# A change to a kernel

A Trainium2 kernel in raw Bass. Each change is traced through the code before it is run; then its result is given, and at the end why.

## The inputs

The reference program's inputs, by name, type and shape:

~~~text
x: float32 [1, 256, 512]
ctx_2048: float32 [1, 4096, 512]
L0_xattn_wq: float32 [512, 512]
L0_xattn_bq: float32 [512]
L0_xattn_wkv: float32 [1024, 512]
L0_xattn_bkv: float32 [1024]
L0_xattn_wp: float32 [512, 512]
L0_xattn_bp: float32 [512]
L0_attn_weight_qkv: float32 [3072, 512]
L0_attn_weight_proj: float32 [512, 2048]
L0_ffn_w_gate_up: float32 [4096, 512]
L0_ffn_w_down: float32 [512, 2048]
~~~

## The kernel

This version passes the check below. Parts that the changes do not touch are left out, as marked.

~~~python
from contextlib import ExitStack
import numpy as np
import concourse.bass as bass
from concourse import mybir
F32 = mybir.dt.float32
F32R = mybir.dt.float32r
BF16 = mybir.dt.bfloat16
ALU = mybir.AluOpType
ACT = mybir.ActivationFunctionType
AX = mybir.AxisListType
P = 128
N = 256
NT = N // P
D = 512
KT = D // P
M = 4096
# ... lines 17 to 38 left out
CTX0 = 2
NCTX = M // D
SK = CTX0 + NCTX
# ... lines 42 to 48 left out
        self.eng, self.sem, self.base, self.n, self.start = eng, sem, 0, 0, 0
# ... lines 50 to 58 left out
def positive(value):
    return not isinstance(value, int) or value > 0
# ... lines 61 to 63 left out
def perceiver(nc, x_in, stream, wq_in, wp_in, bias_cols, bias_rows, out):
    with ExitStack() as ctx:
        def sem(name):
            return ctx.enter_context(nc.semaphore(name))
# ... lines 68 to 81 left out
        swp_row = sb("swp_row", [P, D], F32)
        wp_t = sb("wp_t", [P, KT, D], BF16)
# ... lines 84 to 103 left out
        with ExitStack() as ab:
            v_all = sb("v_all", [P, H, MT, DH], F32, ab)
            with ExitStack() as prep:
                w_raw = sb("w_raw", [P, 2, D], F32, prep)
                w_q = [sb(f"w_q{i}", [P, KT, D], BF16, prep) for i in range(2)]
                wq_t = sb("wq_t", [P, KT, D], BF16, prep)
                ones = sb("ones", [P, P], F32, prep)
                diag = sb("diag", [P, KT, P], F32, prep)
                sx_row = sb("sx_row", [P, N], F32, prep)
                in_q = sb("in_q", [P, NT, D], BF16, prep)
# ... lines 114 to 116 left out
                wq_s = sb("wq_s", [P, KT], F32, prep)
                wp_s = sb("wp_s", [P, KT], F32, prep)
            k_stack = [sb("k_stack0", [P, M], F32R, ab)]
# ... lines 120 to 147 left out
                mask_r = sb("mask_r", [P, P], F32R, c)
                ident_r = sb("ident_r", [P, P], F32R, c)
                kt_h = sb("kt_h", [P, NKV, N], F32R, c)
                kt_l = sb("kt_l", [P, NKV, N], F32R, c)
                vs_h = sb("vs_h", [P, NT, NKV * HD], F32R, c)
                vs_l = sb("vs_l", [P, NT, NKV * HD], F32R, c)
                vg_h = sb("vg_h", [P, NT, HD], F32R, c)
                vg_l = sb("vg_l", [P, NT, HD], F32R, c)
                qt_h = sb("qt_h", [P, QPG, N], F32R, c)
                qt_l = sb("qt_l", [P, QPG, N], F32R, c)
                probs = sb("probs", [P, 2, BLOCKS * P], F32, c)
                pt_h = sb("pt_h", [P, 2, BLOCKS * P], F32R, c)
                pt_l = sb("pt_l", [P, 2, BLOCKS * P], F32R, c)
                ot_h = sb("ot_h", [P, QPG, N], F32R, c)
                ot_l = sb("ot_l", [P, QPG, N], F32R, c)
            with ExitStack() as d:
                gate = sb("gate", [P, 2, D], F32, d)
                hid = sb("hid", [P, 2, D], F32, d)
                ht_h = sb("ht_h", [P, KT, N], F32R, d)
                ht_l = sb("ht_l", [P, KT, N], F32R, d)
        ps = ctx.enter_context(nc.psum_tensor("ps", [P, 8, 512], F32))
        def bank(i):
            return ps[:, i, :]
# ... lines 171 to 177 stand in the diff
        h_ready, l_ready = sem("h_ready"), sem("l_ready")
        piece_loaded = [sem(f"piece_loaded{kt}") for kt in range(KT)]
        piece_wh, piece_h, piece_l = sem("piece_wh"), sem("piece_h"), sem("piece_l")
        wv_loaded = [sem("wv_loaded0"), sem("wv_loaded1")]
        half_h, half_l = sem("half_h"), sem("half_l")
# ... lines 183 to 189 stand in the diff
        quant_ready, tr_done, tr_evac = sem("quant_ready"), sem("tr_done"), sem("tr_evac")
        diag_ready, row_done, row_evac = sem("diag_ready"), sem("row_done"), sem("row_evac")
        q_done, qh_ready, ql_ready = sem("q_done"), sem("qh_ready"), sem("ql_ready")
        q_stored = sem("q_stored")
        v_done, v_evac = sem("v_done"), sem("v_evac")
        k_done, kh_evac, kl_evac = sem("k_done"), sem("kh_evac"), sem("kl_evac")
        k_stored = [sem(f"k_stored{g}") for g in range(KT)]
        ks_loaded = [[sem(f"ks_loaded{i}_{half}") for half in range(2)] for i in range(2)]
        qm_loaded = [sem(f"qm_loaded{i}") for i in range(2)]
        qs_loaded = [sem(f"qs_loaded{i}") for i in range(2)]
        k0_loaded = sem("k0_loaded")
        ones_set = sem("ones_set")
        vh_loaded = [sem(f"vh_loaded{i}") for i in range(2)]
        sums_done, sums_used = sem("sums_done"), sem("sums_used")
        max_done, max_read = sem("max_done"), sem("max_read")
        negm_ready, mrow_done, mrow_ready = sem("negm_ready"), sem("mrow_done"), sem("mrow_ready")
        s_done, exp_done, pv_done = sem("s_done"), sem("exp_done"), sem("pv_done")
        ot_evac, merge_done, o_done = sem("ot_evac"), sem("merge_done"), sem("o_done")
        proj_done = sem("proj_done")
        xhat_ready, xt_done, xth_ready, xtl_ready = sem("xhat_ready"), sem("xt_done"), sem("xth_ready"), sem("xtl_ready")
        mask_ready = sem("mask_ready")
        lin_done, linh_ready, linl_ready = sem("lin_done"), sem("linh_ready"), sem("linl_ready")
# ... lines 212 to 223 left out
        def uses(s):
            return sum(slot(r) == slot(s) for r in range(CTX0 + 1, s + 1))
        def load(sp, s, which):
            sp.dma_start(f_ring[which][:], stream[s]).then_inc(f_loaded[which], 16)
        def high(act, s, which, loads):
            act.wait_ge(f_loaded[which], 16 * loads)
            nc.scalar.copy(h_ring[which][:], f_ring[which][:]).then_inc(h_ready, 1)
        def low(dve, s, which):
            dve.wait_ge(h_ready, s + 1)
            nc.vector.tensor_tensor(l_ring[which][:], f_ring[which][:], h_ring[which][:].bitcast(F32),
                                    ALU.subtract).then_inc(l_ready, 1)
        def seen_keys(st):
            return slice(st * P, st * P + (st + 1) * P)
        def key_bank(c, g):
            return bank(g if isinstance(c, int) and c == 0 else g % 2)
        def value_bank(c, mt):
            return bank((4 if isinstance(c, int) and c == 0 else 2) + mt % 2)
# ... lines 241 to 283 left out
        def token_bank(t, together):
            at = bank(4 if together else 4 + t).bitcast(BF16).rearrange("p (k n) -> p k n", n=P)
            return at[:, KT * t:KT * (t + 1), :] if together else at[:, 0:KT, :]
        def transpose_tokens(t, tok_q):
            to = token_bank(t, tok_q is in_q)
            for kt in range(KT):
                last = nc.tensor.transpose(to[:, kt, :], tok_q[:, t, kt * P:(kt + 1) * P], ident_b[:])
# ... lines 291 to 297 left out
        def is_last(g):
            return isinstance(g, int) and g == NKV - 1
        def is_last_unit(u):
            return isinstance(u, int) and u == FF_UNITS - 1
        def needs_third(u):
            return not isinstance(u, int) or u + 2 < FF_UNITS
        @block.sync
        def _(sp):
            for kt in range(KT):
                sp.dma_start(wkv_raw[:, 0, kt, :], stream[0][:, kt, :]).then_inc(piece_loaded[kt], 16)
                sp.dma_start(f_ring[0][:, kt, :], stream[CTX0][:, kt, :]).then_inc(piece_loaded[kt], 16)
            for half in range(2):
                sp.dma_start(half_of(wkv_raw[:, 1], half), half_of(stream[1], half)).then_inc(wv_loaded[half], 16)
            load(sp, CTX0 + 1, 1)
            sp.wait_ge(l_ready, CTX0)
            load(sp, CTX0 + 2, 0)
# ... lines 314 to 323 left out
            def load_q(to, done, h):
                for r, src in enumerate((qh_dram, qh_dram, ql_dram)):
                    sp.dma_start(to[r * DH:(r + 1) * DH, :].bitcast(F32), src[bass.ts(h, DH), :]).then_inc(done, 16)
            def load_k(p, h, half):
                at = slice(half * M // 2, (half + 1) * M // 2)
                for r, src in enumerate((kh_dram, kl_dram, kh_dram)):
                    sp.dma_start(k_stack[p][r * DH:(r + 1) * DH, at].bitcast(F32),
                                 src[bass.ts(h, DH), at]).then_inc(ks_loaded[p][half], 16)
# ... lines 332 to 336 left out
            def context_chunk(i, k):
                c = 2 * i + k
                last = isinstance(i, int) and c == NCTX - 1
                if k == 0 and not (isinstance(i, int) and i == 0):
                    load_k0(i - 1)
                for g in range(KT):
                    if k == 1 and g == 0 and not (isinstance(i, int) and i == 0):
                        sp.wait_ge(k0_loaded, 48 * i)
                    sp.wait_ge(kh_evac, 4 * c + g + 1)
                    sp.dma_start(kh_dram[g * P:(g + 1) * P, bass.ts(c, D)],
                                 kh_buf[:, g, :].bitcast(F32)).then_inc(k_stored[g], 16)
                    sp.wait_ge(kl_evac, 4 * c + g + 1)
                    sp.dma_start(kl_dram[g * P:(g + 1) * P, bass.ts(c, D)],
                                 kl_buf[:, g, :].bitcast(F32)).then_inc(k_stored[g], 16)
                    if isinstance(i, int) and c == 1 and g < 2:
                        load_wp(g)
                    if last and g == 0:
                        load_k0(NCTX // 2 - 1)
                    if g == 1:
                        sp.wait_ge(l_ready, c + 4)
                        load(sp, c + 5, 1 - k)
            context_chunk(0, 0)
            context_chunk(0, 1)
            store_q()
            sp.wait_ge(q_stored, 32 * KT)
            load_q(q_max[0], qm_loaded[0], 0)
            load_q(q_stack[0], qs_loaded[0], 0)
            with sp.Fori(1, NCTX // 2 - 1) as i:
                context_chunk(i, 0)
                context_chunk(i, 1)
            context_chunk(NCTX // 2 - 1, 0)
            load_q(q_max[1], qm_loaded[1], 1)
            context_chunk(NCTX // 2 - 1, 1)
            for half in range(2):
                load_k(1, 1, half)
            for g in range(KT):
                sp.wait_ge(k_stored[g], 32 * NCTX)
            load_q(q_stack[1], qs_loaded[1], 1)
            def load_v(p, h):
                sp.dma_start(v_head[p][:], v_all[:, h, :, :]).then_inc(vh_loaded[p], 16)
            sp.wait_ge(v_evac, MT)
            for h in range(2):
                load_v(h, h)
            def load_head_after(h, p):
                if not (isinstance(h, int) and h == 0):
                    sp.wait_ge(pv_done, 8 * h)
                    load_v(1 - p, h + 1)
                sp.wait_ge(max_done, 16 * h + 16)
                load_q(q_max[p], qm_loaded[p], h + 2)
                for half in range(2):
# ... lines 387 to 390 left out
            with sp.Fori(0, H // 2 - 2) as i:
# ... lines 392 to 398 left out
            with sp.Fori(0, (FF0 - SK) // 2 - 2) as i:
                for k in range(2):
                    sp.wait_ge(l_ready, 2 * i + SK + 3 + k)
                    load(sp, 2 * i + SK + 4 + k, k)
            sp.wait_ge(o_done, NT * H)
            load(sp, FF0, 2)
            for s in (FF0 + 1, FF0 + 2):
                sp.wait_ge(l_ready, s - 2)
                load(sp, s, slot(s))
            with sp.Fori(1, FF_UNITS) as u:
                for k, which in enumerate((2, 0, 1)):
                    sp.wait_ge(l_ready, 3 * u + FF0 + k - 2)
                    load(sp, 3 * u + FF0 + k, which)
            for t in range(NT):
                sp.wait_ge(down_added, t + 1)
                sp.dma_start(out[t * P:(t + 1) * P, :], x_cur[:, t, :]).then_inc(out_stored, 16)
            sp.wait_ge(out_stored, 16 * NT)
        @block.gpsimd
        def _(pool):
            order = Order(pool, pool_order)
            def inverse_roots(nth):
                for t in range(NT):
                    pool.wait_ge(var_ready, NT * nth + t + 1)
                    nc.gpsimd.tensor_tensor(rstd[:, t:t + 1], var_eps[:, t:t + 1], minus_half[:, t:t + 1],
                                            ALU.pow).then_inc(rstd_ready, 1)
# ... lines 424 to 430 stand in the diff
            nc.gpsimd.memset(ones_col[:], 1.0).then_inc(ones_set, 1)
            inverse_roots(0)
            pool.wait_ge(ql_ready, KT)
            pool.wait_ge(ones_set, 1)
            nc.gpsimd.memset(k_stack[0][SPLIT_ROWS:P, :].bitcast(F32), 1.0).then_inc(ones_set, 1)
            pool.wait_ge(k_done, KT * NCTX)
            pool.wait_ge(ones_set, 2)
            nc.gpsimd.memset(k_stack[1][SPLIT_ROWS:P, :].bitcast(F32), 1.0).then_inc(ones_set, 1)
            def sum_chunks(h, p):
                for n, c in enumerate(SUM_CHUNKS[1:]):
                    pool.wait_ge(exp_done, 8 * h + c + 1)
                    if n == 0:
                        wait(pool, sums_used, h - 1)
                    else:
                        pool.wait_ge(sums_done, NSUMS * h + n)
                    nc.gpsimd.tensor_tensor(p_sum[:, p, :], p_ring[:, 0, :] if n == 0 else p_sum[:, p, :],
                                            p_ring[:, c % 4, :], ALU.add).then_inc(sums_done, 1)
            for g in range(KT):
                pool.wait_ge(k_stored[g], 32 * NCTX)
            for h in range(2):
                sum_chunks(h, h)
            with pool.Fori(1, H // 2 - 1) as i:
                sum_chunks(2 * i, 0)
                sum_chunks(2 * i + 1, 1)
            sum_chunks(H - 2, 0)
            pool.wait_ge(o_done, NT * H)
            order.step(nc.gpsimd.memset(mask[:], 0.0))
            nc.gpsimd.affine_select(out=mask[:], in_=mask[:], compare_op=ALU.is_ge, fill=MASKED, base=0,
# ... lines 459 to 470 left out
            with pool.Fori(0, NKV - 1) as g:
# ... lines 472 to 477 left out
        def _(act):
            for kt in range(KT):
                act.wait_ge(piece_loaded[kt], 32)
                to_h = nc.scalar.copy(h_ring[0][:, kt, :], f_ring[0][:, kt, :])
# ... lines 482 to 484 left out
                    to_h.then_inc(h_ready, 2)
            act.dma_start(biases[:], bias_cols).then_inc(biases_loaded, 16)
            act.dma_start(x_cur[:], x_in.rearrange("(t p) d -> p t d", p=P)).then_inc(x_loaded, 16)
            for half in range(2):
                act.dma_start((o_all, w_raw)[half][:], wq_in.rearrange("(o p) i -> p o i", p=P)[
                    :, 2 * half:2 * half + 2, :]).then_inc(w_loaded[half], 16)
            act.dma_start(bv_row[:], bias_rows[:, 0:D]).then_inc(rows_loaded, 16)
            act.dma_start(bp_row[:], bias_rows[:, D:2 * D]).then_inc(rows_loaded, 16)
            for half in range(2):
                act.wait_ge(wv_loaded[half], 16)
                nc.scalar.copy(half_of(wkv_h[1], half), half_of(wkv_raw[:, 1], half)).then_inc(
                    h_ready if half else half_h, 1)
            act.wait_ge(biases_loaded, 16)
            def evacuate_tokens(transposed_before, tok_t):
                for t in range(NT):
                    act.wait_ge(tr_done, transposed_before + (NT if tok_t is in_t else t + 1))
                    nc.scalar.copy(tok_t[:, :, t * P:(t + 1) * P], token_bank(t, tok_t is in_t)).then_inc(tr_evac, 1)
            def evacuate_transposed(count, banks, to):
                act.wait_ge(tr_done, count)
                for i, b in enumerate(banks):
                    per = KT // len(banks)
                    nc.scalar.copy(to[:, per * i:per * (i + 1), :].rearrange("p k n -> p (k n)"),
# ... lines 507 to 514 stand in the diff
                    act.wait_ge(k_done, 4 * c + g + 1)
                    wait(act, k_stored[g], 32 * c)
                    nc.scalar.activation(kh_buf[:, g, :], key_bank(c, g), ACT.Identity,
                                         bias=biases[:, KT + g:KT + g + 1]).then_inc(kh_evac, 1)
                if first:
                    high(act, CTX0 + 1, 1, 1)
                if second:
# ... lines 522 to 540 stand in the diff
                act.wait_ge(sums_used, h + 1)
                nc.scalar.copy(o_t[:], bank(7)).then_inc(ot_evac, 1)
            def maximum_row(h, p):
                act.wait_ge(mrow_done, h + 1)
                nc.scalar.copy(q_stack[p][SPLIT_ROWS:SPLIT_ROWS + MAX_ROWS, :], maximum_row_bank()).then_inc(mrow_ready, 1)
            def exponentials(h, first=False):
                for c in range(CHUNKS):
                    if c == 2 and not first:
                        evacuate_output(h - 1)
                    act.wait_ge(s_done, 8 * h + c + 1)
                    wait(act, pv_done, 8 * h + c - 3)
                    summed = SUMS_BEFORE[c]
                    if summed is not None:
                        wait(act, sums_done, NSUMS * h + summed)
                    nc.scalar.activation(p_ring[:, c % 4, :], ps[:, 2 * (c % 2):2 * (c % 2) + 2, :].rearrange(
                        "p b n -> p (b n)"), ACT.Exp, scale=XSCALE).then_inc(exp_done, 1)
            maximum_row(0, 0)
            exponentials(0, first=True)
            maximum_row(1, 1)
            with act.Fori(0, H // 2 - 1) as i:
                exponentials(2 * i + 1)
                maximum_row(2 * i + 2, 0)
                exponentials(2 * i + 2)
# ... lines 564 to 567 left out
            high(act, SV, 1, uses(SV))
            def normalized_high(nth):
                for u in range(2):
                    act.wait_ge(xt_done, 2 * nth + u + 1)
                    nc.scalar.copy(xt_h[:, 2 * u:2 * u + 2, :].rearrange("p k n -> p (k n)"),
# ... lines 573 to 576 left out
            for u in range(2):
                act.wait_ge(lin_done, 1 + u)
                nc.scalar.copy(flat(kt_h[:, 2 * u:2 * u + 2, :]), bank(4 + u)).then_inc(linh_ready, 1)
            high(act, SQ0, 0, uses(SQ0))
            for t in range(NT):
                act.wait_ge(lin_done, 3 + t)
                nc.scalar.copy(vs_h[:, t, :], bank(4 + t)).then_inc(linh_ready, 1)
            high(act, SQ0 + 1, 1, uses(SQ0 + 1))
# ... lines 585 to 602 left out
            def group(g):
                first, more = isinstance(g, int) and g == 0, not is_last(g)
                def transposed_high(j):
                    act.wait_ge(pt_done, 4 * g + j + 1)
                    wait(act, av_done, 4 * g + j - 1)
                    nc.scalar.copy(pt_h[:, j % 2, :], bank(2)[:, 0:BLOCKS * P]).then_inc(pth_ready, 1)
                def output_high(j):
                    act.wait_ge(av_done, 4 * g + j + 1)
                    nc.scalar.copy(ot_h[:, j, :], bank(3)[:, 0:N]).then_inc(oth_ready, 1)
                def half_high(w, half):
                    if half == 0:
                        act.wait_ge(f_loaded[w], 16 * (g + SQ0 // 2 + w))
                    at = slice(half * KT // 2, (half + 1) * KT // 2)
                    ins = nc.scalar.copy(h_ring[w][:, at, :], f_ring[w][:, at, :])
# ... lines 617 to 646 left out
                else:
                    high(act, FF0, 2, uses(FF0))
# ... lines 649 to 658 left out
                else:
                    high(act, FF0 + 1, 0, uses(FF0 + 1))
# ... lines 661 to 665 left out
            with act.Fori(1, NKV - 1) as g:
# ... lines 667 to 669 left out
            high(act, FF0 + 2, 1, uses(FF0 + 2))
# ... lines 671 to 675 left out
            def hidden_high(u, v):
# ... lines 677 to 679 left out
                nc.scalar.copy(flat(ht_h[:, 2 * v:2 * v + 2, :]), hid[:, v, :]).then_inc(hth_ready, 1)
            def unit(u):
                silu(u, 1)
                hidden_high(u, 1)
                if not is_last_unit(u):
                    act.wait_ge(gu_done, 4 * u + 4)
                    high(act, 3 * u + FF0 + 4, 0, u + uses(FF0 + 1) + 1)
                    silu(u + 1, 0)
                    act.wait_ge(gu_done, 4 * u + 6)
                    high(act, 3 * u + FF0 + 5, 1, u + uses(FF0 + 2) + 1)
                    hidden_high(u + 1, 0)
                    if needs_third(u):
                        high(act, 3 * u + FF0 + 6, 2, u + 3)
            silu(0, 0)
            hidden_high(0, 0)
            act.wait_ge(gu_done, 2)
            high(act, FF0 + 3, 2, 2)
            unit(0)
            with act.Fori(1, FF_UNITS - 2) as u:
                unit(u)
            unit(FF_UNITS - 2)
            unit(FF_UNITS - 1)
# ... lines 702 to 707 stand in the diff
                dve.wait_ge(piece_wh, kt + 1)
                nc.vector.tensor_tensor(wkv_l[0][:, kt, :], wkv_raw[:, 0, kt, :], wkv_h[0][:, kt, :].bitcast(F32),
                                        ALU.subtract).then_inc(piece_l if kt < KT - 1 else l_ready, 1)
                wait_piece(dve, kt, piece_h, h_ready, 1)
                nc.vector.tensor_tensor(l_ring[0][:, kt, :], f_ring[0][:, kt, :], h_ring[0][:, kt, :].bitcast(F32),
                                        ALU.subtract).then_inc(piece_l if kt < KT - 1 else l_ready, 1)
            for half in range(2):
                dve.wait_ge(h_ready if half else half_h, CTX0 + 1 if half else 1)
                nc.vector.tensor_tensor(half_of(wkv_l[1], half), half_of(wkv_raw[:, 1], half),
                                        half_of(wkv_h[1], half).bitcast(F32),
                                        ALU.subtract).then_inc(l_ready if half else half_l, 1)
            dve.wait_ge(biases_loaded, 16)
            def quantize_weight_half(nth, scales, between=None):
                half = nth % 2
                raw = (o_all, w_raw)[half]
                dve.wait_ge(w_loaded[half], 16 * (nth // 2 + 1))
                quantize(order, raw[:], w_amax[:, 0:2], scales[:, 2 * half:2 * half + 2], w_inv[:, 0:2], 2, between)
# ... lines 725 to 731 stand in the diff
            def weight_row():
                dve.wait_ge(row_done, 1)
                for o in range(KT):
# ... lines 735 to 746 stand in the diff
                    dve.wait_ge(qh_ready, g + 1)
                    nc.vector.scalar_tensor_tensor(out=ql_buf[:, g, :].bitcast(F32R), in0=q_f, scalar=biases[:, g:g + 1],
                                                   in1=qh_buf[:, g, :], op0=ALU.add,
                                                   op1=ALU.subtract).then_inc(ql_ready, 1)
                    dve.wait_ge(ql_ready, g + 1)
            def k_low(c, g):
                dve.wait_ge(kh_evac, 4 * c + g + 1)
                nc.vector.scalar_tensor_tensor(out=kl_buf[:, g, :], in0=key_bank(c, g),
                                               scalar=biases[:, KT + g:KT + g + 1],
                                               in1=kh_buf[:, g, :].bitcast(F32), op0=ALU.add,
                                               op1=ALU.subtract).then_inc(kl_evac, 1)
            for g in range(KT):
                k_low(0, g)
            dve.wait_ge(x_loaded, 16)
            for t in range(NT):
                row_statistics(order, t)
            normalize_rows(dve, 0)
            dve.wait_ge(xhat_ready, NT)
            low(dve, CTX0 + 1, 1)
            quantize_tokens(order, x_hat, in_q)
# ... lines 767 to 775 stand in the diff
            for t in range(NT):
                order.step(nc.vector.tensor_tensor(x_cur[:, t, :], x_cur[:, t, :], bp_row[:], ALU.add))
            weight_row()
            split_queries()
            def first_maxima(first, last, mc0=0):
                for j in range(first, last):
                    dve.wait_ge(max_done, 2 * mc0 + j + 1)
                    nc.vector.reduce_max(m_part[:, mc0 + j // NT, j % NT:j % NT + 1], bank(4 + j % 2),
                                         AX.X).then_inc(max_read, 1)
            def chunk_maxima(h, first, last):
                for j in range(first, last):
                    dve.wait_ge(max_done, 16 * h + j + 1)
                    nc.vector.reduce_max(m_part[:, j // NT, j % NT:j % NT + 1], maximum_bank(j),
                                         AX.X).then_inc(max_read, 1)
            def context_chunk(i, k):
                c = 2 * i + k
                for g in range(KT):
                    k_low(c, g)
                    if g == 1:
                        low(dve, c + 3, 1 - k)
                if k == 0:
                    first_maxima(0, 4, 2 * i - 2)
            with dve.Fori(1, NCTX // 2) as i:
                context_chunk(i, 0)
                context_chunk(i, 1)
# ... lines 801 to 829 left out
            def head(h, after=True):
                first = isinstance(h, int) and h == 0
# ... lines 832 to 838 left out
            with dve.Fori(0, H // 2 - 2) as i:
# ... lines 840 to 863 left out
            for t in range(NT):
                dve.wait_ge(proj_done, t + 1)
                order.step(nc.vector.scalar_tensor_tensor(out=x_hat[:, t, :], in0=bank(t), scalar=tok_s[:, t:t + 1],
                                                          in1=swp_row[:], op0=ALU.mult, op1=ALU.mult))
# ... lines 868 to 872 left out
            def low_of(to, whole, high_part, done):
                nc.vector.tensor_tensor(to, whole, high_part.bitcast(F32), ALU.subtract).then_inc(done, 1)
# ... lines 875 to 880 left out
            low(dve, SV, 1)
# ... lines 882 to 884 left out
            low(dve, SQ0, 0)
# ... lines 886 to 888 left out
            low(dve, SQ0 + 1, 1)
# ... lines 890 to 908 left out
            def group(g):
                first, more = isinstance(g, int) and g == 0, not is_last(g)
# ... lines 911 to 948 left out
            with dve.Fori(1, NKV - 1) as g:
# ... lines 950 to 959 left out
            low(dve, FF0 + 1, 0)
            low(dve, FF0 + 2, 1)
# ... lines 962 to 969 left out
            def unit(u):
                hidden(u, 1)
                hidden_low(u, 1)
                if not is_last_unit(u):
                    low(dve, 3 * u + FF0 + 4, 0)
                    hidden(u + 1, 0)
                    low(dve, 3 * u + FF0 + 5, 1)
                    hidden_low(u + 1, 0)
                    if needs_third(u):
                        low(dve, 3 * u + FF0 + 6, 2)
            hidden(0, 0)
            hidden_low(0, 0)
            low(dve, FF0 + 3, 2)
            unit(0)
            with dve.Fori(1, FF_UNITS - 2) as u:
# ... lines 985 to 989 left out
                nc.vector.tensor_tensor(x_cur[:, t, :], x_cur[:, t, :], bank(4 + t), ALU.add).then_inc(down_added, 1)
        @block.tensor
        def _(pe):
            def at128(t):
                return slice(t * P, (t + 1) * P)
            def keep_busy(count, to):
                for _ in range(count):
                    nc.tensor.matmul(bank(to)[:, 0:P], ident[:], ident[:], start=True, stop=True)
            def split_chunk(s):
                pe.wait_ge(h_ready, s + 1)
                pe.wait_ge(l_ready, s + 1)
            def transpose_weights(which, banks):
                for kt in range(KT):
                    to = bank(banks[kt // 2]).bitcast(BF16)
                    for ot in range(KT):
                        last = nc.tensor.transpose(to[:, (kt % 2) * D + ot * P:(kt % 2) * D + (ot + 1) * P],
                                                   w_q[which][:, ot, at128(kt)], ident_b[:])
                return last
            def prepare_queries():
                pe.wait_ge(diag_ready, NT)
                nc.tensor.matmul(bank(5)[:, 0:N], ones[:], diag[:, 0:NT, :].rearrange("p a n -> p (a n)"),
                                 start=True, stop=True).then_inc(row_done, 1)
# ... lines 1012 to 1037 stand in the diff
                                 k_stack[0][0:SPLIT_ROWS, k_at], start=True, stop=True).then_inc(max_done, 1)
            def maxima(h, p, loads, first, last):
                for j in range(first, last):
                    if j == 0:
                        pe.wait_ge(qm_loaded[p], 48 * loads)
                    if j % 8 == 0:
                        pe.wait_ge(ks_loaded[p][j // 8], 48 * (loads - 1 + p))
                    if j == 0:
                        pe.wait_ge(max_read, 16 * h - 1)
                    elif j == 1:
                        pe.wait_ge(max_read, 16 * h)
                    elif j == 4:
                        pe.wait_ge(mrow_ready, h)
                    else:
                        pe.wait_ge(max_read, 16 * h + (j - 1 if j in (2, 3) else j - 2))
                    nc.tensor.matmul(maximum_bank(j), q_max[p][0:SPLIT_ROWS, at128(j % NT)],
                                     k_stack[p][0:SPLIT_ROWS, j // NT * D:(j // NT + 1) * D],
                                     start=True, stop=True).then_inc(max_done, 1)
            def context_chunk(i, k):
                c = 2 * i + k
                first, second, last_one = (isinstance(i, int) and c == n for n in (0, 1, NCTX - 1))
                if not first:
                    split_chunk(c + CTX0)
# ... lines 1061 to 1065 left out
                        pe.wait_ge(piece_wh, kt + 1)
                        wait_piece(pe, kt, piece_h, h_ready, 1)
                        for g in range(KT):
                            nc.tensor.matmul(key_bank(c, g), wkv_h[0][:, kt, at128(g)], h_ring[k][:, kt, :],
                                             start=kt == 0, stop=False)
                        wait_piece(pe, kt, piece_l, l_ready, 2)
                        for g in range(KT):
                            nc.tensor.matmul(key_bank(c, g), wkv_l[0][:, kt, at128(g)], h_ring[k][:, kt, :],
                                             start=False, stop=False)
                            last = nc.tensor.matmul(key_bank(c, g), wkv_h[0][:, kt, at128(g)], l_ring[k][:, kt, :],
                                                    start=False, stop=kt == KT - 1)
                            if kt == KT - 1:
                                last.then_inc(k_done, 1)
                else:
                    for g in range(KT):
                        wait(pe, kl_evac, 4 * c + g - 1)
                        for kt in range(KT):
                            last = key_block(g, kt)
                        last.then_inc(k_done, 1)
                if first:
                    pe.wait_ge(half_h, 1)
                    pe.wait_ge(half_l, 1)
                if second:
# ... lines 1089 to 1096 stand in the diff
                            split_chunk(CTX0)
                        last = three_pass(value_bank(c, mt), h_ring[k][:, kt, at128(mt)], l_ring[k][:, kt, at128(mt)],
                                          wkv_h[1][:, kt, :], wkv_l[1][:, kt, :], kt == 0, kt == KT - 1)
                    last.then_inc(v_done, 1)
                    if k == 0 and not first:
                        if mt == 0:
# ... lines 1103 to 1108 stand in the diff
                        for j in (10 + 2 * mt, 11 + 2 * mt):
                            first_maximum_tile(j, slice(j // NT * D, (j // NT + 1) * D), j - 1)
                    if last_one and mt == 3:
                        maxima(1, 1, 1, 0, 2)
                if k == 1 and not second:
# ... lines 1114 to 1121 stand in the diff
                context_chunk(i, 0)
                context_chunk(i, 1)
            context_chunk(NCTX // 2 - 1, 0)
            context_chunk(NCTX // 2 - 1, 1)
            def maximum_rows(h):
                pe.wait_ge(negm_ready, NT * h + NT)
                wait(pe, o_done, NT * (h - 1))
                for t in range(NT):
                    last = nc.tensor.matmul(maximum_row_bank()[:, at128(t)], neg_hl[:, t, :], ident[:],
                                            start=True, stop=True)
                last.then_inc(mrow_done, 1)
            def merge(h, last_two=False):
                pe.wait_ge(ot_evac, h + 1)
                if not last_two:
                    pe.wait_ge(max_read, 16 * (h + 2) + 14)
                else:
                    pe.wait_ge(o_done, NT * h)
                for t in range(2 * NT):
                    last = nc.tensor.transpose(merge_bank()[:, at128(t)], o_t[:, at128(t)], ident[:])
                last.then_inc(merge_done, 1)
            def scores(h, p, loads, c):
                if c == 0:
                    pe.wait_ge(mrow_ready, h + 1)
                    pe.wait_ge(qs_loaded[p], 48 * loads)
                if isinstance(h, int) and 8 * h + c == 1:
                    pe.wait_ge(v_evac, MT)
# ... lines 1148 to 1228 left out
            with nc.tensor.Fori(0, H // 2 - 2) as i:
# ... lines 1230 to 1234 left out
            keep_busy(2, 3)
            merge(H - 1, last_two=True)
            for t in range(NT):
                keep_busy(2 if t else 10, 3)
                pe.wait_ge(quant_ready, NT + t + 1)
                transpose_tokens(t, out_q).then_inc(tr_done, 1)
            keep_busy(2, 3)
            for t in range(NT):
                pe.wait_ge(tr_evac, 7 + t)
                for kt in range(KT):
                    last = nc.tensor.matmul(bank(t), out_t[:, kt, at128(t)], wp_t[:, kt, :], start=kt == 0,
                                            stop=kt == KT - 1)
                last.then_inc(proj_done, 1)
            def transpose_normalized(nth):
                keep_busy(16 if nth == 1 else 10, 3)
# ... lines 1250 to 1257 left out
                keep_busy(3, 3)
            def project_to_columns(w, u, to, after_norm=None):
                for v in range(2):
                    whole = to[:, v * N:(v + 1) * N]
# ... lines 1262 to 1294 left out
            def scores(j, g):
                pe.wait_ge(linl_ready, 2 * g + 5 + j // 2)
                wait(pe, pe_ready, 8 * g + 2 * j - 2)
                if isinstance(g, int) and g == 0 and j == 0:
                    pe.wait_ge(mask_rounded, 2)
                for st in range(NT):
                    to = bank(j % 2)[:, seen_keys(st)]
                    three_pass(to, qt_h[:, j, at128(st)], qt_l[:, j, at128(st)], kt_h[:, g, 0:(st + 1) * P],
                               kt_l[:, g, 0:(st + 1) * P], True, True)
                    last = nc.tensor.matmul(to[:, st * P:(st + 1) * P], ident_r[:], mask_r[:], start=False, stop=True,
                                            skip_group_check=True)
                last.then_inc(sc_done, 1)
            def group(g):
                first, more = isinstance(g, int) and g == 0, not is_last(g)
# ... lines 1309 to 1385 left out
            with nc.tensor.Fori(1, NKV - 1) as g:
# ... lines 1387 to 1394 left out
            def unit(u):
# ... lines 1396 to 1400 left out
                for half in range(2):
                    pe.wait_ge(htl_ready, 2 * u + half + 1)
                    for t in range(NT):
                        for kt in (2 * half, 2 * half + 1):
                            last = three_pass(bank(4 + t), ht_h[:, kt, at128(t)], ht_l[:, kt, at128(t)],
                                              h_ring[w][:, kt, :], l_ring[w][:, kt, :],
                                              isinstance(u, int) and u == 0 and kt == 0,
# ... lines 1408 to 1412 left out
            with nc.tensor.Fori(1, FF_UNITS - 1) as u:
                unit(u)
            unit(FF_UNITS - 1)
def kernel(**inputs):
# ... lines 1417 to 1435 left out
    chunks += [packed(context_t[:, c * D:(c + 1) * D]) for c in range(NCTX)]
# ... lines 1437 to 1463 left out
~~~

## The check

Each version is built for the chip and then run in the instruction-level simulator with its race detector on. The run must end, and the outputs must be finite and agree with the reference within bounds. A version can fail by a data race, a semaphore race, a deadlock, NaN or inf, wrong values, a read of memory that it has not written, or a refusal by the build. The simulator fills memory that was never written with NaN and refuses most reads of bytes that still belong to an earlier tile.

## Change 1, to the kernel above

~~~diff
--- before.py
+++ after.py
@@ -171,7 +171,7 @@
         wkv_raw = v_all[:].rearrange("p h m d -> p (h m d)")[:, 0:2 * KT * D].rearrange(
             "p (w k n) -> p w k n", w=2, k=KT)
         bp_row = swp_row
-        q_f = diag[:, 0:NT, :].rearrange("p t n -> p (t n)")
+        q_f = in_q[:].rearrange("p t d -> p (t d)").bitcast(F32)[:, 0:N]
         qh_buf = x_hat[:].rearrange("p t (g n) -> p (t g) n", n=N)
         ql_buf = o_all[:].rearrange("p t (g n) -> p (t g) n", n=N)
         f_loaded = [sem(f"f_loaded{i}") for i in range(3)]
@@ -183,7 +183,7 @@
         x_loaded, rows_loaded, w_loaded = sem("x_loaded"), sem("rows_loaded"), [sem("w_loaded0"), sem("w_loaded1")]
         biases_loaded = sem("biases_loaded")
         w_used = sem("w_used")
-        consts_ready = sem("consts_ready")
+        consts_ready, ones_ready = sem("consts_ready"), sem("ones_ready")
         pool_order, dve_order = sem("pool_order"), sem("dve_order")
         dve_order_b, dve_order_c = sem("dve_order_b"), sem("dve_order_c")
         var_ready, rstd_ready = sem("var_ready"), sem("rstd_ready")
@@ -424,7 +424,6 @@
             order.step(nc.gpsimd.memset(minus_half[:], -0.5))
             for tile in (ident, ident_b):
                 order.step(nc.gpsimd.memset(tile[:], 0.0))
-            nc.gpsimd.memset(ones[:], 1.0).then_inc(consts_ready, 1)
             for tile in (ident, ident_b):
                 nc.gpsimd.affine_select(out=tile[:], in_=tile[:], compare_op=ALU.not_equal, fill=1.0, base=0,
                                         pattern=[[-1, P]], channel_multiplier=1).then_inc(consts_ready, 1)
@@ -507,8 +506,8 @@
                                    bank(b).bitcast(BF16)).then_inc(tr_evac, 1)
             def context_chunk(i, k):
                 c = 2 * i + k
-                first, second = (isinstance(i, int) and c == n for n in range(2))
-                if not first:
+                first, second, third = (isinstance(i, int) and c == n for n in range(3))
+                if not first and not third:
                     act.wait_ge(v_done, 4 * c)
                     high(act, c + 3, 1 - k, i + 1)
                 for g in range(KT):
@@ -522,19 +521,21 @@
                     act.wait_ge(row_done, 1)
                     nc.scalar.copy(sx_row[:], bank(5)[:, 0:N]).then_inc(row_evac, 1)
                     evacuate_tokens(0, in_t)
-                    evacuate_transposed(3, (6, 7), wq_t)
                 for mt in range(4):
-                    if second and mt == 3:
-                        evacuate_transposed(4, (4, 5), wp_t)
+                    if second and mt == 1:
+                        evacuate_transposed(3, (6, 7), wq_t)
                     act.wait_ge(v_done, 4 * c + mt + 1)
                     nc.scalar.copy(v_all[:, :, 4 * c + mt, :],
                                    value_bank(c, mt).rearrange("p (h d) -> p h d", d=DH)).then_inc(v_evac, 1)
                 if second:
+                    high(act, CTX0 + 3, 1, 2)
+                    evacuate_transposed(4, (4, 5), wp_t)
                     act.wait_ge(row_done, 2)
-                    nc.scalar.copy(swp_row[:], bank(6)).then_inc(row_evac, 1)
-            context_chunk(0, 0)
-            context_chunk(0, 1)
-            with act.Fori(1, NCTX // 2) as i:
+                    nc.scalar.copy(swp_row[:], bank(2)).then_inc(row_evac, 1)
+            for i in range(2):
+                context_chunk(i, 0)
+                context_chunk(i, 1)
+            with act.Fori(2, NCTX // 2) as i:
                 context_chunk(i, 0)
                 context_chunk(i, 1)
             def evacuate_output(h):
@@ -702,6 +703,7 @@
         @block.vector
         def _(dve):
             order = Order(dve, dve_order)
+            nc.vector.memset(ones[:], 1.0).then_inc(ones_ready, 1)
             for kt in range(KT):
                 dve.wait_ge(piece_loaded[kt], 32)
                 nc.vector.tensor_copy(wkv_h[0][:, kt, :], wkv_raw[:, 0, kt, :]).then_inc(piece_wh, 1)
@@ -725,7 +727,7 @@
                 nc.vector.tensor_scalar_max(w_q[nth // 2][:, 2 * half:2 * half + 2, :], raw[:], -QMAX).then_inc(w_used, 1)
                 dve.wait_ge(w_used, nth + 1)
             def token_row():
-                dve.wait_ge(consts_ready, 3)
+                dve.wait_ge(consts_ready, 2)
                 for t in range(NT):
                     nc.vector.tensor_scalar(diag[:, t, :], ident[:], tok_s[:, t:t + 1], None,
                                             ALU.mult).then_inc(diag_ready, 1)
@@ -735,12 +737,12 @@
                     nc.vector.tensor_scalar(diag[:, o, :], ident[:], wp_s[:, o:o + 1], None,
                                             ALU.mult).then_inc(diag_ready, 1)
             def split_queries():
-                dve.wait_ge(row_evac, 2)
+                dve.wait_ge(row_evac, 1)
                 for g in range(KT):
                     dve.wait_ge(q_done, g // 2 + 1)
                     at = slice((g % 2) * N, (g % 2 + 1) * N)
                     order.step(nc.vector.scalar_tensor_tensor(
-                        out=q_f, in0=bank(7 if g < 2 else 4)[:, at], scalar=wq_s[:, g:g + 1], in1=sx_row[:],
+                        out=q_f, in0=bank(6 + g // 2)[:, at], scalar=wq_s[:, g:g + 1], in1=sx_row[:],
                         op0=ALU.mult, op1=ALU.mult))
                     nc.vector.tensor_scalar(qh_buf[:, g, :].bitcast(F32R), q_f, biases[:, g:g + 1], None,
                                             ALU.add).then_inc(qh_ready, 1)
@@ -767,9 +769,9 @@
             quantize_weight_half(0, wq_s, between=lambda: k_low(1, 0))
             token_row()
             k_low(1, 1)
-            low(dve, CTX0 + 2, 0)
             quantize_weight_half(1, wq_s, between=lambda: k_low(1, 2))
             k_low(1, 3)
+            low(dve, CTX0 + 2, 0)
             for nth in (2, 3):
                 quantize_weight_half(nth, wp_s)
             dve.wait_ge(rows_loaded, 32)
@@ -1012,26 +1014,27 @@
                 for t in range(NT):
                     pe.wait_ge(quant_ready, t + 1)
                     transpose_tokens(t, in_q).then_inc(tr_done, 1)
+            def transpose_wq():
                 pe.wait_ge(w_used, 2)
                 transpose_weights(0, (6, 7)).then_inc(tr_done, 1)
             def transpose_wp():
                 pe.wait_ge(w_used, 4)
-                pe.wait_ge(tr_evac, 4)
                 pe.wait_ge(row_evac, 1)
                 transpose_weights(1, (4, 5)).then_inc(tr_done, 1)
             def project_queries():
-                pe.wait_ge(diag_ready, KT + NT)
-                nc.tensor.matmul(bank(6), ones[:], diag[:].rearrange("p a n -> p (a n)"), start=True,
-                                 stop=True).then_inc(row_done, 1)
+                pe.wait_ge(tr_evac, 4)
                 for g in range(KT):
-                    if g == 2:
-                        pe.wait_ge(tr_evac, 6)
-                    to = bank(7 if g < 2 else 4)[:, (g % 2) * N:(g % 2 + 1) * N]
+                    to = bank(6 + g // 2)[:, (g % 2) * N:(g % 2 + 1) * N]
                     for kt in range(KT):
                         last = nc.tensor.matmul(to, wq_t[:, kt, at128(g)], in_t[:, kt, :], start=kt == 0,
                                                 stop=kt == KT - 1)
                     if g % 2 == 1:
                         last.then_inc(q_done, 1)
+            def weight_row():
+                pe.wait_ge(v_evac, 7)
+                pe.wait_ge(diag_ready, KT + NT)
+                nc.tensor.matmul(bank(2), ones[:], diag[:].rearrange("p a n -> p (a n)"), start=True,
+                                 stop=True).then_inc(row_done, 1)
             def first_maximum_tile(j, k_at, read):
                 wait(pe, max_read, read)
                 nc.tensor.matmul(bank(4 + j % 2), q_max[0][0:SPLIT_ROWS, at128(j % NT)],
@@ -1089,8 +1092,10 @@
                     pe.wait_ge(v_evac, 4)
                     prepare_queries()
                 for mt in range(4):
-                    if second and mt == 3:
-                        transpose_wp()
+                    if second and mt == 1:
+                        transpose_wq()
+                    if k == 0 and not first and mt == 0:
+                        pe.wait_ge(row_evac, 2)
                     wait(pe, v_evac, 4 * c + mt - 1)
                     for kt in range(KT):
                         if first and mt == 0 and kt == KT // 2:
@@ -1103,6 +1108,7 @@
                             pe.wait_ge(qm_loaded[0], 48)
                             pe.wait_ge(k0_loaded, 48 * i)
                             pe.wait_ge(ql_ready, KT)
+                            pe.wait_ge(tr_evac, 6)
                         first_maximum_tile(mt, bass.ts(2 * i - 2 + mt // NT, D), 0 if mt < 2 else 4 * i - 5 + mt)
                     if last_one and mt in (1, 2):
                         pe.wait_ge(k0_loaded, 48 * 4)
@@ -1114,8 +1120,12 @@
                     pe.wait_ge(max_read, 4 * i)
                 if second:
                     project_queries()
-            pe.wait_ge(consts_ready, 3)
-            keep_busy(7, 7)
+                    transpose_wp()
+                    weight_row()
+            pe.wait_ge(ones_ready, 1)
+            for _ in range(11):
+                nc.tensor.matmul(bank(7)[:, 0:P], ones[:], ones[:], start=True, stop=True)
+            pe.wait_ge(consts_ready, 2)
             context_chunk(0, 0)
             context_chunk(0, 1)
             with nc.tensor.Fori(1, NCTX // 2 - 1) as i:
~~~

### Trace

1. The hunks in order.
- `q_f` moves from `diag` to the first N fp32 words of `in_q`.
- A semaphore `ones_ready` is added.
- The `ones` memset leaves GpSimd, so `consts_ready` now ends at 2.
- ScalarE `context_chunk`: the high split for chunk 2 moves to the end of chunk 1. `wq_t` evacuates at mt 1, `wp_t` after the loop, and `swp_row` comes from bank 2. The chunks of i = 0, 1 are unrolled.
- VectorE memsets `ones`. `token_row` waits for 2, and `split_queries` waits for `row_evac` 1 and reads banks 6 and 7. `low(dve, CTX0 + 2, 0)` moves after `k_low(1, 3)`.
- TensorE: `transpose_wq` goes to mt 1 of chunk 1. After chunk 1 come `project_queries`, `transpose_wp`, then `weight_row` into bank 2. Waits on `row_evac` 2 and `tr_evac` 6 appear, and the opening warm-up uses `ones`.

2. `q_f` size and legality. `in_q` is [P, 2, 512] bf16, 2048 bytes, so 512 fp32 words; 256 are taken. Its readers are the token transposes on TensorE. VectorE writes `q_f` only after `q_done` 1, which comes from a matmul issued after those transposes, and the Trainium skill's TensorE page states that matmuls complete in program order. Between trips, `ql_ready` g + 1 guards reuse. Closed.

3. `ones` and constants. TensorE waits for `ones_ready` 1 before its first read, and the later row matmuls follow on the same queue. `consts_ready` receives two increments, from the `ident` and `ident_b` selects; both printed waits now ask for 2. Closed.

4. Does the high split keep its count? `h_ready` goes 2 from the pieces, 3 from `wkv_h[1]`, 4 from chunk 0's `high`, 5 from chunk 1's, 6 from `high(act, CTX0 + 3, 1, 2)`. In the passing order chunk c = 2 called `high(act, 5, 1, 2)` after `v_done` 8. Now the mt = 3 trip of chunk 1 waits for 4 + 3 + 1 = 8 first, and `third` skips the old call. `f_loaded[1]` reaches 32 through sync's `load(sp, 5, 1)`, which waits for `l_ready` 4. That wait also puts the VectorE read of `h_ring[1]` in `low(dve, 3, 1)` before the overwrite. Closed.

5. Can the moved `low` of stream 4 deadlock? Sync in chunk 1, g = 1, waits for `l_ready` 5. The low now stands behind half 1 and `k_low(1, 2)`, `k_low(1, 3)`. Those need `kh_evac` 7 and 8, hence `k_done` 8 and `k_stored[2..3]` of 32, which are chunk 0 stores already issued by sync. TensorE's g = 3 needs `kl_evac` 6, from `k_low(1, 1)`, which stands earlier. No cycle appears.

6. PSUM in chunk 1. Tokens are in bank 4 and the row in bank 5. `transpose_wq` fills 6 and 7, giving `tr_done` 3; ScalarE copies them as `tr_evac` 3 and 4. `project_queries` waits for `tr_evac` 4 before rewriting 6 and 7. VectorE reads bank 6 after `q_done` 1 while TensorE writes bank 7: different banks. `transpose_wp` rewrites 4 (its copies were `tr_evac` 1 and 2) and 5 (`row_evac` 1). Closed.

7. Bank 2. In chunk 1, mt 0 and 2 use bank 2 + mt % 2 = 2; the mt 2 evacuation is `v_evac` 7, which `weight_row` waits for. ScalarE reads it into `swp_row` after `row_done` 2, and the chunk 2 value pass waits for `row_evac` 2. The first maximum tile in banks 4 and 5 waits for `tr_evac` 6. The alias `bp_row = swp_row` is read by the adds that precede VectorE's `weight_row`, so `diag_ready` 6 follows them. Closed.

8. Progress after chunk 1. TensorE gives `q_done` 2, then needs `w_used` 4 and `diag_ready` 6, both produced by VectorE before `split_queries`. ScalarE then meets `tr_done` 4 and `row_done` 2. No cycle is visible; `load_wp` is left out.

9. The weight transposes now come after the projection. Which waits relied on the old order? `w_q`, `wq_t`, `ones`, `diag` and `in_q` belong to `prep`, which closes before `k_stack = [sb("k_stack0", [P, M], F32R, ab)]`. The new tensor reuses that space: `k_stack0` has 4096 × 4 = 16384 bytes per partition. The first `prep` tensors are `w_raw` 4096, `w_q0` 4096, `w_q1` 4096, `wq_t` 4096, together 16384. With the stacked scopes, `w_q1` lies at bytes 8192 to 12287 of `k_stack0`. The `sb` body is left out, but GpSimd's wait for `ql_ready` before its memset fits exactly this reuse.

10. Who orders the reuse? GpSimd runs `pool.wait_ge(ql_ready, KT)`, `pool.wait_ge(ones_set, 1)`, then `nc.gpsimd.memset(k_stack[0][SPLIT_ROWS:P, :].bitcast(F32), 1.0)`. `ql_ready` 4 comes from VectorE's last trip in `split_queries`, whose TensorE wait is `q_done` 2.
Before the change, `transpose_wp` stood at mt 3 of chunk 1, ahead of `project_queries`, so `q_done` 2 implied its reads of `w_q[1]` were complete.
After the change, the order on TensorE is project (`q_done` 2), then `transpose_weights(1, (4, 5))`, giving `tr_done` 4.

11. Is there another path from `tr_done` 4 to that memset? `split_queries` dropped to `row_evac` 1, where the former 2 was posted by ScalarE only after `wp_t` evacuation and the second row. VectorE's `weight_row` waits only for `row_done` 1. GpSimd's `inverse_roots(0)` waits for `var_ready` only. `tr_evac` 6 is waited for on TensorE alone, in chunk 2. So none exists: the memset of partitions SPLIT_ROWS to 127 over all 4096 columns and the transposes' reads of `w_q[1]` on all 128 partitions are unordered.

12. Would values break? About sixteen short transposes run while VectorE still has several operations for g = 2 and 3, so the reads probably finish first and values likely survive. Nothing enforces that order. `ones` and `diag` lie beyond the 16 KiB and the tensors over them are in left-out lines, so no finding is drawn there.

13. Weighing: counts, banks and progress close. The one open fault is the GpSimd memset of `k_stack0` against the late reads of `w_q[1]`, resting on stacked placement of `prep`. It is missing ordering on every schedule, so the race detector is expected to report it; wrong values would need an unlucky timing. The forecast is a data race.

Verdict before the run: it fails with a data race (chance of passing: 12 in 100).

### Result

The version failed with a data race.

~~~text
RaceCondition: Single-core race (core 0)
WRITE(k_stack0) without proper synchronization with prior op READ(w_q1) which is PE instruction #245, but this WRITE is only synchronized with PE instructions through #244.
Prior Instruction I-2898 :  PE Matmult wait:S[row_evac]>=1 out=[dt.bfloat16@ps_set+4096:[[8192, 128], [1, 128]]] in=[dt.bfloat16@ident_b_set:[[128, 128], [1, 128]], dt.bfloat16@w_q1_set:[[2048, 128], [1, 128]]] start_tensor_calc=True stop_tensor_calc=True is_transpose=True tile_size=(128, 128) tile_position=(0, 0) 
Current Instruction I-579 :  PL Memset wait:S[ones_set]>=1 out=[dt.float32@k_stack0_set+393216:[[4096, 32], [1, 4096]]] mode=Const constant=1065353216  update:S[ones_set]++1
~~~

## Trying a fix

Steps 9 to 11 found this: I-579 is the GpSimd memset of `k_stack0`, and I-2898, a `transpose_wp` read of `w_q1`, is PE #245, while `ql_ready` orders only through #244. A repair must make `ql_ready` 4 follow `row_done` 2, which also covers the late reads of `ones` and `diag`.

~~~diff
--- before.py
+++ after.py
@@ -747,4 +747,6 @@
                     nc.vector.tensor_scalar(qh_buf[:, g, :].bitcast(F32R), q_f, biases[:, g:g + 1], None,
                                             ALU.add).then_inc(qh_ready, 1)
+                    if g == KT - 1:
+                        dve.wait_ge(row_done, 2)
                     dve.wait_ge(qh_ready, g + 1)
                     nc.vector.scalar_tensor_tensor(out=ql_buf[:, g, :].bitcast(F32R), in0=q_f, scalar=biases[:, g:g + 1],
~~~

`row_done` 2 is posted by the matmul behind `transpose_wp`, so `ql_ready` 4 now carries every late TensorE read of `prep` to GpSimd and, likely through `store_q`, to sync's query loads. No deadlock should arise: `weight_row` on TensorE needs `v_evac` 7, `diag_ready` 6, `w_used` 4 and `row_evac` 1, none produced after the new wait. The remaining risk is another reuse hidden in left-out allocations or a second fault behind the first. Chance of passing: 85 in 100.

The patched version passed the check.

The run confirms that `row_done` 2 before the last `ql_ready` clears the report without a deadlock; the patched version was not run on a chip. It cures the fault, but holds VectorE's last low trip until the weight-row matmul has completed. The sentence before the patch that a repair "must make `ql_ready` 4 follow `row_done` 2" is too strong: GpSimd waiting for `tr_done` 4 would order the reported pair. The sync path through `store_q` rests on left-out lines, and no run tested it alone.

## Why change 1 failed

The deciding rule is in the message: the write must be synchronised with the prior read. Before the change, `transpose_wp()` stood ahead of `project_queries()`, and `split_queries` also waited for `row_evac` 2; both protections went. The Trainium skill's architecture page calls unsynchronised concurrent access a real hazard, so a chip could overwrite weights not yet transposed with the bits of fp32 1.0. Whether timing would expose it was not run.

The trace in hindsight. The forecast was right. Step 10 decided it, with step 11 ruling out another path.

Step 9 rested on the left-out `sb` body for stacked placement; the message confirms that `w_q1` and `k_stack0` share bytes. Step 12's "values likely survive" is a guess, not run. Step 8 left `load_wp` open; the patched version leaves that order as it was and passes, so no deadlock arose there.

The trace did not examine sync's `load_q` and `load_k0` against the late TensorE reads. The order of `load_q` likely vanished too, and the patched version likely restores it through `ql_ready` 4 and `store_q`; `store_q` and `load_k0` are left out. The trace named no second fault, and the patched version showed none.

To carry over. When a block of reads moves later on its engine, check each semaphore that released the buffers it reads: here `ql_ready` stopped covering the `w_q[1]` reads once they followed `q_done` 2, so a writer over the bytes of those late reads needs an edge that follows them.
